# A change to a kernel

A Trainium2 kernel in Tile. Each change is traced through the code before it is run; then its result is given, and at the end why.

## The inputs

From the reference program:

~~~python
kernel_name = 'mk_seq_postln_d1_jaxref_r8_3449e5'
~~~

The reference program's inputs, by name, type and shape:

~~~text
L0_attn_x: float32 [2, 1024, 256]
L0_attn_Wq: float32 [256, 256]
L0_attn_Wk: float32 [256, 64]
L0_attn_Wv: float32 [256, 64]
L0_attn_Wo: float32 [256, 256]
L0_ffn_router_w: float32 [8, 256]
L0_ffn_gate_up_proj: float32 [8, 256, 1024]
L0_ffn_down_proj: float32 [8, 512, 256]
L0_ffn_shared_gate_w: float32 [256, 512]
L0_ffn_shared_up_w: float32 [256, 512]
L0_ffn_shared_down_w: float32 [512, 256]
~~~

## The kernel

This version passes the check below. Parts that the changes do not touch are left out, as marked.

~~~python
from contextlib import ExitStack
import concourse.bass as bass
import concourse.tile as tile
from concourse import mybir
from concourse.bass import ts
from concourse.masks import make_identity
from concourse._compat import with_exitstack
F32 = mybir.dt.float32
I32 = mybir.dt.int32
AF = mybir.ActivationFunctionType
ALU = mybir.AluOpType
AX = mybir.AxisListType
PSUM = bass.MemoryType.PSUM
P = 128
N_HEAD = 16
N_KV = 4
REP = N_HEAD // N_KV
HD = 16
PAD = 32
ROW_POS = 0
ROW_MAX = 1
ROW_HEAD = 16
EPS = 1e-5
MASKED = -3.0e38
LEAD = 10
MANUAL = {
# ... lines 27 to 32 left out
def alibi_slopes():
    start = 2.0 ** (-(2.0 ** (-(4 - 3))))
    return [start * start**i for i in range(N_KV)]
# ... lines 36 to 51 left out
):
    nc = tc.nc
    B, T, C = x.shape
    E, _, F2 = gate_up.shape
    FF = F2 // 2
    KC = C // P
    FC = FF // P
    QT = T // P
    NTT = B * QT
    TB = 512
    TPB = TB // P
    HALF = N_KV // 2
    OWN = 2
    NO = NTT - OWN
    QU = 4
    QP = P // QU
    SLOTS = E * OWN * P
    MORE = NO * P
    ROW = C + 4
    NUM, WT = C, C + 1
    GROUPS = [(0, QT), (QT + TPB, TPB), (QT, TPB)]
# ... lines 73 to 75 left out
    const = ctx.enter_context(tc.tile_pool(name="const", bufs=1))
    stat = ctx.enter_context(tc.tile_pool(name="stat", bufs=4))
    attn_scope = ExitStack()
    acon = attn_scope.enter_context(tc.tile_pool(name="acon", bufs=1))
    xs = const.tile([P, NTT, ROW], F32, tag="xs", name="xs")
    wq_raw = acon.tile([P, KC, C], F32, tag="wq_raw", name="wq_raw")
    wk_raw = acon.tile([P, KC, N_KV * HD], F32, tag="wk_raw", name="wk_raw")
    wv_sb = acon.tile([P, KC, N_KV * HD], F32, tag="wv", name="wv_sb")
    wo_sb = acon.tile([P, KC, C], F32, tag="wo", name="wo_sb")
    rw_raw = acon.tile([E, C], F32, tag="rw_raw", name="rw_raw")
# ... lines 86 to 93 left out
    sh_gu = const.tile([P, KC, F2], F32, tag="sh_gu", name="sh_gu")
    sh_d = const.tile([P, FC, C], F32, tag="sh_d", name="sh_d")
    mnegs = []
    for i in range(2):
        m = acon.tile([P, REP, N_KV, PAD], F32, tag=f"mneg{i}", name=f"mneg{i}")
        nc.gpsimd.memset(m, 0.0)
        mnegs.append(m)
    ident = const.tile([P, P], F32, tag="ident", name="ident")
    make_identity(nc, ident)
    neg_half = const.tile([P, 1], F32, tag="neg_half", name="neg_half")
    nc.gpsimd.memset(neg_half, -0.5)
    wq_r = acon.tile([P, KC, REP, N_KV, HD], F32, tag="wq_r", name="wq_r")
    wk_pad = acon.tile([P, KC, N_KV, PAD], F32, tag="wk_pad", name="wk_pad")
# ... lines 107 to 117 left out
    rowsel = acon.tile([P, 2], F32, tag="rowsel", name="rowsel")
    qbias = acon.tile([P, 1], F32, tag="qbias", name="qbias")
    slopes = acon.tile([P, N_KV], F32, tag="slopes", name="slopes")
# ... lines 121 to 127 left out
    kaug = acon.tile([P, T], F32, tag="kaug", name="kaug")
# ... lines 129 to 132 left out
    causal = acon.tile([P, P], F32, tag="causal", name="causal")
# ... lines 134 to 144 left out
    for b in range(B):
        v = acon.tile([P, QT, N_KV, PAD], F32, tag=f"v{b}", name=f"v_{b}")
# ... lines 147 to 149 left out
    iota_e = const.tile([P, E], F32, tag="iota_e", name="iota_e")
# ... lines 151 to 153 left out
    ones = const.tile([P, P], F32, tag="ones", name="ones")
    nc.gpsimd.memset(ones, 1.0)
    before = const.tile([P, P], F32, tag="before", name="before")
# ... lines 157 to 165 left out
    hot = const.tile([P, NTT, E], F32, tag="hot", name="hot")
    top = const.tile([P, NTT], F32, tag="top", name="top")
    first_e = const.tile([P, NTT], F32, tag="first_e", name="first_e")
    rank_f = const.tile([P, NTT], F32, tag="rank_f", name="rank_f")
    slots = const.tile([P, NTT], I32, tag="slots", name="slots")
    slots2 = const.tile([P, NTT], I32, tag="slots2", name="slots2")
    cum = const.tile([P, NTT + 1, E], F32, tag="cum", name="cum")
    nc.gpsimd.memset(cum[:, 0], 0.0)
    more_e = const.tile([P, NO * QU], I32, tag="more_e", name="more_e")
    how_many = const.tile([P, 1], I32, tag="how_many", name="how_many")
    x1T = const.tile([P, KC, NTT * P], F32, tag="x1T", name="x1T")
    rwT = acon.tile([P, KC, E], F32, tag="rwT", name="rwT")
    logits = const.tile([P, NTT, E], F32, tag="logits", name="logits")
# ... lines 179 to 182 left out
    more_xt = more_x.rearrange("(n p) c -> p n c", p=P)
# ... lines 184 to 187 left out
    def layernorm(t):
        st = stat.tile([P, nc.vector.BN_STATS_DIM], F32, tag="bn", name="bn")
        mv = stat.tile([P, nc.vector.BN_AGGR_DIM], F32, tag="mv", name="mv")
        rstd = stat.tile([P, 1], F32, tag="rstd", name="rstd")
        nc.vector.bn_stats(st, t)
        nc.vector.bn_aggr(mv, st)
        nc.vector.tensor_scalar_add(rstd, mv[:, 1:2], EPS)
        nc.gpsimd.tensor_tensor(rstd, rstd, neg_half, ALU.pow)
        return lambda: nc.vector.tensor_scalar(
            t, t, mv[:, 0:1], rstd, ALU.subtract, ALU.mult
        )
    def scatter(to, rows, index, last, group):
        inst = nc.gpsimd.indirect_dma_start(
            out=to,
            out_offset=bass.IndirectOffsetOnAxis(ap=index, axis=0),
            in_=rows,
            in_offset=None,
            bounds_check=last,
            oob_is_err=False,
        )
        tc.declare_no_dep(inst.ins, group=group, reason="rows differ")
        tc.add_to_no_dep_group(group, inst.ins)
    def scatter_x(tt):
        scatter(slot_x, xs[:, tt, :], slots[:, tt : tt + 1], SLOTS - 1, "x")
    def scatter_more(tt):
        scatter(more_x, xs[:, tt, :], slots2[:, tt : tt + 1], MORE - 1, "more")
    with (
        tc.tile_pool(name="xT", bufs=1) as xTp,
        tc.tile_pool(name="qk", bufs=2) as qkp,
        tc.tile_pool(name="probT", bufs=4) as ptp,
        tc.tile_pool(name="rowmax", bufs=2) as mp,
        tc.tile_pool(name="y", bufs=2) as yp,
        tc.tile_pool(name="rt", bufs=1) as rtp,
        tc.tile_pool(name="sh", bufs=1) as shp,
        tc.tile_pool(name="ps_st", bufs=6, space=PSUM) as ps_st,
        tc.tile_pool(name="ps_y", bufs=1, space=PSUM) as ps_y,
        tc.tile_pool(name="ps_m", bufs=1, space=PSUM) as ps_m,
        tc.manual_schedule(engines=MANUAL),
    ):
        qT, kT, xT = {}, {}, {}
        def pj_tile(name):
            return ps_m.tile([P, 512], F32, tag="m", name=name)
        def own_tiles(b, xTb):
            xT[b] = xTb
            kT[b] = qkp.tile([P, T], F32, tag="kT", name=f"kT_{b}")
            qT[b] = qkp.tile([P, REP, T], F32, tag="qT", name=f"qT_{b}")
        def other_rows(b, i, copy):
            copy(qT[b][:, :, i : i + 512], qbias.unsqueeze(2).broadcast_to([P, REP, 512]))
        def project(dst, b, w, cols):
            for c in range(KC):
                nc.tensor.matmul(
                    dst, lhsT=w(c), rhs=xT[b][:, c, cols], start=(c == 0), stop=(c == KC - 1)
                )
        def wq_of(m):
            return lambda c: wq_r[:, c, 2 * m : 2 * m + 2].rearrange("p r g d -> p (r g d)")
        def wk_of(c):
            return wk_pad[:, c].rearrange("p g d -> p (g d)")
        def bank(name):
            return ps_st.tile([P, 512], F32, tag="st", name=name)
        def turn_x(b, i):
            if b not in xT:
                xTb = ptp.tile([P, KC, T], F32, tag="pT", name=f"xT_{b}")
                own_tiles(b, xTb)
                for j in range(0, T, 512):
                    other_rows(b, j, nc.gpsimd.tensor_copy)
            for c in range(KC):
                tp = bank("xtp")
                for j in range(4):
                    nc.tensor.transpose(tp[:, ts(j, P)], xs[:, b * QT + i + j, ts(c, P)], ident)
                nc.scalar.copy(xT[b][:, c, i * P : (i + 4) * P], tp)
# ... lines 258 to 273 left out
        def do_q(b, i):
            cols = slice(i * P, (i + 4) * P)
            stage = ptp.tile([P, N_KV, 512], F32, tag="pT", name="q_all")[:, :2]
# ... lines 277 to 292 left out
        def projections():
            pieces = []
            for h, after in zip(halves, [*halves[1:], None]):
                if h != halves[0]:
                    pieces.append((14, lambda h=h: do_kv(*h)))
                if after:
                    pieces.append((4, lambda h=after: turn_x(*h)))
                pieces.append((14, lambda h=h: do_q(*h)))
            return pieces
        def first_projections():
            own_tiles(0, xTp.tile([P, KC, T], F32, tag="xT", name="xT_0"))
# ... lines 304 to 308 left out
            for c in range(KC):
                tp = bank("xtp0")
                for j in range(4):
                    nc.tensor.transpose(tp[:, ts(j, P)], xs[:, j, ts(c, P)], ident)
                nc.scalar.copy(xT[0][:, c, cols], tp)
            other_rows(0, 0, nc.scalar.copy)
            other_rows(0, 512, nc.gpsimd.tensor_copy)
# ... lines 316 to 319 left out
        def s_units(b, qt):
            units, done = [], 0
            while done <= qt:
                n = 4 if qt + 1 - done >= 4 else 2 if qt + 1 - done >= 2 else 1
                units = [(r, 4 // n, done, n) for r in range(0, REP, 4 // n)] + units
                done += n
            return [(b, qt, *u) for u in units]
        rowmax, parts = {}, {}
        def start_s(unit, h, j):
            b, qt, r0, nr, key, n = unit
            if (b, qt) not in rowmax:
# ... lines 331 to 333 left out
                rowmax[b, qt] = (
                    mp.tile([P, N_KV, REP, P], F32, tag="diag", name="diag"),
                    mp.tile([P, N_KV, REP, 4], F32, tag="past", name="past", bufs=6),
                )
                parts[b, qt] = {qt: 0}
            if key != qt:
                parts[b, qt].setdefault(key, len(parts[b, qt]))
            g = h * HALF + j
            rows = slice(g * PAD, (g + 1) * PAD)
            sp = bank("s_ps")
            return sp, [
                lambda r=r: nc.tensor.matmul(
                    sp[:, r * n * P : (r + 1) * n * P],
                    lhsT=qT[b][rows, r0 + r, ts(qt, P)],
                    rhs=kT[b][rows, key * P : (key + n) * P],
                    start=True,
                    stop=True,
                )
                for r in range(nr)
            ]
        def end_s(unit, h, sp, last):
            b, qt, r0, nr, key, n = unit
            diag, past = rowmax[b, qt]
# ... lines 357 to 371 left out
            for j in range(HALF):
                to, block = diag[:, h * HALF + j, heads], sp[j][:, :, past_n * P :]
                if j == 0:
                    bound = causal.unsqueeze(1).broadcast_to([P, nr, P])
                    nc.vector.tensor_tensor(to, block, bound, ALU.min)
                else:
                    nc.scalar.copy(to, block)
            if r0 + nr < REP or not last:
                return
            nc.gpsimd.affine_select(
# ... lines 382 to 389 left out
            for g in range(N_KV):
                chores.append(
                    (
                        slot + (1 if slot < 0 else 2),
                        (b, qt),
                        lambda g=g: nc.vector.tensor_reduce(
                            past[:, g, :, 0], diag[:, g], AX.X, ALU.max, negate=True
                        ),
# ... lines 398 to 400 left out
        def join_maxima(b, qt):
            for c in [c for c in chores if c[1] == (b, qt)]:
                chores.remove(c)
                c[2]()
            past = rowmax.pop((b, qt))[1]
            nc.vector.tensor_reduce(
                mnegs[qt % 2][:, :, :, ROW_MAX].rearrange("p r g -> p g r"),
                past[:, :, :, : len(parts[b, qt])],
                AX.X,
                ALU.min,
            )
        def spread_maxima(b, qt):
            mT = ps_m.tile([P, REP, P], F32, tag="m", name="mT")
            for r in range(REP):
                nc.tensor.transpose(
                    mT[:, r, :], mnegs[qt % 2][:, r].rearrange("p g d -> p (g d)"), ident
                )
            q = mp.tile([P, REP, P], F32, tag="qS", name="qS")
            nc.vector.tensor_add(q, qT[b][:, :, ts(qt, P)], mT)
            qS[b, qt] = q
            with_chore.add(slot)
        probs, yTs = {}, {}
        def start_t(b, qt, kt, h, j):
            g = h * HALF + j
            rows = slice(g * PAD, (g + 1) * PAD)
            tp = bank("t_ps")
            return tp, [
                lambda: nc.tensor.matmul(
                    tp,
                    lhsT=kT[b][rows, ts(kt, P)],
                    rhs=qS[b, qt][rows].rearrange("p r q -> p (r q)"),
                    start=True,
                    stop=True,
                )
            ]
        def end_t(b, qt, kt, h, tp):
            if (b, qt, kt) not in probs:
                if kt == qt:
                    p = ptp.tile([P, N_KV, 512], F32, tag="pD", name="pD", bufs=2)
                else:
                    p = ptp.tile([P, N_KV, 512], F32, tag="pT", name="pT")
# ... lines 442 to 457 left out
            )
            at(
                slot + (3 + h if qt >= 3 else 1),
                lambda: nc.scalar.activation(p, p, AF.Exp),
            )
        def product(b, qt, kt, start, stop, part=None):
            cols = slice(0, 512) if part is None else ts(part, 256)
            p = probs[b, qt, kt] if part == 0 else probs.pop((b, qt, kt))
            if start and part != 1:
                yTs[b, qt] = ps_y.tile([P, 512], F32, tag="y", name="yT")
            for g in range(N_KV):
                nc.tensor.matmul(
                    yTs[b, qt][g * PAD : (g + 1) * PAD, cols],
                    lhsT=vs[b][:, kt, g, :],
                    rhs=p[:, g, cols],
                    start=start and part != 1,
                    stop=stop and part != 0,
                )
            if stop and part != 0:
                posts.append([slot + (2 if s_queue and slot % 2 else 1), finish(b, qt)])
                posts[-1].append(next(posts[-1][1]))
        def small_tile(shape, name):
            if bursts_left:
                return ps_m.tile(shape, F32, tag="m", name=name)
            return ps_st.tile(shape, F32, tag="st", name=name)
        def finish(b, qt):
            tt = b * QT + qt
            y_raw = yp.tile([P, REP, P], F32, tag="y_raw", name="y_raw")
            y_n = yp.tile([P, N_KV, REP, HD], F32, tag="y_n", name="y_n")
            y_nT = yp.tile([P, KC, P], F32, tag="y_nT", name="y_nT")
# ... lines 488 to 493 left out
            rs = stat.tile([P, REP, N_KV], F32, tag="rs", name="rs")
# ... lines 495 to 499 left out
            )
            yield 1, 2 if s_queue else 1
            tp = small_tile([P, KC, P], "ytp")
            for c in range(KC):
# ... lines 504 to 514 left out
            with_chore.add(slot)
            norm = [lambda: norm.append(layernorm(xs[:, tt, :C]))]
            def go_on():
                if norm:
                    norm.pop()()
            if s_queue:
                with_chore.add(slot + 1)
                at(slot + 1, go_on)
                at(slot + 3, go_on)
                yield 1, 4
            else:
                go_on()
                go_on()
# ... lines 528 to 545 left out
        def route(k, spread):
            t0, n = GROUPS[k]
            k0 = sum(g[1] for g in GROUPS[:k])
            full = [P, n, E]
            ts_ = slice(t0, t0 + n)
# ... lines 551 to 564 left out
            for t in range(n):
                if spread and t % 2 == 0:
                    yield 0, 1
                nc.vector.tensor_add(cum[:, k0 + t + 1], cum[:, k0 + t], hot[:, t0 + t])
# ... lines 569 to 575 left out
            nc.tensor.matmul(
                rank2, lhsT=before, rhs=hot_.rearrange("p t e -> p (t e)"), start=True, stop=False
            )
            nc.tensor.matmul(
                rank2,
                lhsT=ones,
                rhs=cum[:, k0 : k0 + n].rearrange("p t e -> p (t e)"),
                start=False,
                stop=True,
            )
            place_f = rtp.tile([P, QT, E], F32, tag="place_f", name="place_f")[:, :n]
            slot_f = rtp.tile([P, QT], F32, tag="slot_f", name="slot_f")[:, :n]
            past_f = rtp.tile([P, QT], F32, tag="past_f", name="past_f")[:, :n]
# ... lines 589 to 592 left out
            nc.vector.tensor_scalar(
                past_f, rank_, float(OWN * P), float(SLOTS), ALU.is_ge, ALU.mult
            )
            nc.vector.tensor_scalar(first_, first_, float(E), float(OWN * P), ALU.add, ALU.mult)
            nc.vector.tensor_add(slot_f, rank_, first_)
            nc.vector.tensor_add(slot_f, slot_f, past_f)
# ... lines 599 to 603 left out
        def shared_pieces(tb):
            h = []
            def gate_and_up(f):
                if not h:
                    while chores:
                        chores.pop(0)[2]()
                    h.append(mp.tile([P, FC, TB], F32, tag="diag", name="h_sh"))
                gu = [bank("gu_sh") for k in range(2)]
                for k in range(2):
                    for c in range(KC):
                        col = k * FF + f * P
                        nc.tensor.matmul(
                            gu[k],
                            lhsT=sh_gu[:, c, col : col + P],
                            rhs=x1T[:, c, ts(tb, TB)],
                            start=(c == 0),
                            stop=(c == KC - 1),
                        )
                th = shp.tile([P, TB], F32, tag="th", name="th")
                nc.scalar.activation(th, gu[0], AF.Tanh, scale=0.5)
                nc.vector.scalar_tensor_tensor(
                    h[0][:, f], th, 1.0, gu[0], ALU.add, ALU.mult
                )
                nc.vector.scalar_tensor_tensor(
                    h[0][:, f], h[0][:, f], 0.5, gu[1], ALU.mult, ALU.mult
                )
            def down(i):
                dp = bank("dp_sh").rearrange("p (j c) -> p j c", c=C)
                for j in range(2):
                    for f in range(FC):
                        nc.tensor.matmul(
                            dp[:, j],
                            lhsT=h[0][:, f, ts(i + j, P)],
                            rhs=sh_d[:, f, :],
# ... lines 638 to 640 left out
                for j in range(2):
                    tt = tb * TPB + i + j
                    z = shp.tile([P, C], F32, tag="z", name="z_sh", bufs=2)
                    nc.vector.tensor_add(z, xs[:, tt, :C], dp[:, j])
                    nc.sync.dma_start(out=z_dram[ts(tt, P), :], in_=z)
            return [lambda f=f: gate_and_up(f) for f in range(FC)] + [
                lambda i=i: down(i) for i in range(0, TPB, 2)
            ]
        order = [(0, qt) for qt in range(QT)] + [(1, qt) for qt in reversed(range(QT))]
        steps, first = [], {}
        for b, qt in order:
            first[b, qt] = len(steps)
            steps += [(b, qt, kt) for kt in [qt, *range(qt)]]
        s_queue = [u for b, qt in order for u in s_units(b, qt)]
        slot = 0
        deferred, posts, products = [], [], []
        half = False
        chores, with_chore = [], set()
        seen, routed = set(), 0
        bursts_left = True
        tail = [p for tb in (0, 1, 3) for p in shared_pieces(tb)]
        def at(when, what):
            deferred.append((when, what))
        def run(*bursts):
            bursts = [list(m) for m in bursts]
            while any(bursts):
                for m in bursts:
                    for mm in m[:1]:
                        mm()
                    del m[:1]
        def after_burst():
            for d in [d for d in deferred if d[0] <= slot]:
                deferred.remove(d)
                d[1]()
        def advance(p):
            p[2] = next(p[1], None)
            if p[2] is None:
                posts.remove(p)
            else:
                p[0] = slot + p[2][1]
        def pieces(room, many=False):
            while True:
                for p in posts:
                    if p[0] <= slot and p[2][0] <= room:
                        if p[2][0] and not many:
                            room = 0
                        advance(p)
                        break
                else:
                    return
        def maxima():
            n = 0
            for k in order:
                if slot == 2 * first[k] - 4:
                    join_maxima(*k)
                if slot == 2 * first[k] - 3:
                    spread_maxima(*k)
                    n += 1
            return n
        def start_route(spread):
            nonlocal routed
            if routed < len(GROUPS):
                t0, k = GROUPS[routed]
                if seen.issuperset(range(t0, t0 + k)):
                    posts.append([slot + 1, route(routed, spread)])
                    posts[-1].append(next(posts[-1][1]))
                    routed += 1
        def chore():
            if slot not in with_chore and chores and chores[0][0] <= slot:
                chores.pop(0)[2]()
        def next_product():
            nonlocal half
            if not products or products[0][0] > slot:
                return False
            args = products[0][1]
            free = not (
                any(p[0] <= slot + 1 and p[2][0] for p in posts)
                or any(slot + 1 == 2 * n - 3 for n in first.values())
                or (len(products) > 1 and products[1][0] <= slot + 1)
            )
            if half:
                product(*products.pop(0)[1], part=1)
                half = False
                return False
            if free and (slot % 2 or not args[4]) and len(s_queue) > 1:
                product(*args, part=0)
                half = True
            else:
                product(*products.pop(0)[1])
            return True
        def gap(room):
            nonlocal slot
            after_burst()
            start_route(True)
            full = next_product()
            if maxima() or (full and len(posts) < 2):
                room = 0
            pieces(room)
            chore()
            slot += 1
        def wide_gap():
            nonlocal slot
            after_burst()
            start_route(False)
            if products and products[0][0] <= slot + 1:
                product(*products.pop(0)[1])
            if not maxima():
# ... lines 748 to 757 left out
        def last_gap():
            nonlocal slot
            slot += 1
            after_burst()
            start_route(False)
            while products:
                product(*products.pop(0)[1])
            pieces(4, many=True)
            if tail:
                tail.pop(0)()
            slot += 1
        first_projections()
        rps = ps_m.tile([P, KC, E], F32, tag="m", name="rps")
# ... lines 771 to 773 left out
        fill = projections()
        total = left = sum(p[0] for p in fill)
        slot = -LEAD
        for k in range(LEAD):
# ... lines 778 to 780 left out
            for h in range(2):
                end_s(unit, h, [sp for sp, _ in sps[h]], h == 1)
            while fill and left * LEAD > total * (LEAD - 1 - k):
                left -= fill[0][0]
                fill.pop(0)[1]()
            gap(0)
        nc.sync.dma_start(out=sh_gu[:, :, :FF], in_=sh_gate.rearrange("(c p) f -> p c f", p=P))
        nc.sync.dma_start(out=sh_gu[:, :, FF:], in_=sh_up.rearrange("(c p) f -> p c f", p=P))
        nc.sync.dma_start(out=sh_d, in_=sh_down.rearrange("(c p) n -> p c n", p=P))
        empty = shp.tile([P, ROW], F32, tag="th", name="empty")
        nc.gpsimd.memset(empty, 0.0)
        nc.gpsimd.memset(empty[:, NUM : NUM + 1].bitcast(I32), NTT * P)
        for to in (slot_xt, more_xt):
            n = to.shape[1]
            nc.sync.dma_start(out=to, in_=empty.unsqueeze(1).broadcast_to([P, n, ROW]))
        for n, (b, qt, kt) in enumerate(steps):
            last = n + 1 == len(steps) or steps[n + 1][:2] != (b, qt)
            made = []
            if kt != qt:
                made.append((2 * n + 2, (b, qt, kt, kt == 0, False)))
            if last:
                ready = max(2 * n + 2, 2 * first[b, qt] + (7 if qt >= 3 else 4))
                made.append((ready, (b, qt, qt, qt == 0, True)))
            if s_queue:
                unit = s_queue.pop(0)
                for h in range(2):
                    t, s = [], []
                    for j in range(HALF):
                        t.append(start_t(b, qt, kt, h, j))
                        s.append(start_s(unit, 1 - h, j))
                    run(t[0][1], s[0][1], t[1][1], s[1][1])
                    end_t(b, qt, kt, h, [tp for tp, _ in t])
# ... lines 813 to 815 left out
                    gap(6)
            else:
                t = [[start_t(b, qt, kt, h, j) for j in range(HALF)] for h in range(2)]
                run(*[m for hs in t for _, m in hs])
# ... lines 820 to 822 left out
                wide_gap()
        bursts_left = False
        while products or posts or routed < len(GROUPS):
            last_gap()
        after_burst()
# ... lines 828 to 830 left out
    with (
        tc.tile_pool(name="wgu", bufs=1) as wgup,
        tc.tile_pool(name="zt", bufs=1) as zp,
        tc.tile_pool(name="h", bufs=2) as hp,
        tc.tile_pool(name="act", bufs=2) as actp,
        tc.tile_pool(name="slot", bufs=4) as slp,
        tc.tile_pool(name="ps_gu", bufs=2, space=PSUM) as ps_gu,
        tc.tile_pool(name="ps_d", bufs=2, space=PSUM) as ps_d,
        tc.tile_pool(name="ps_t", bufs=2, space=PSUM) as ps_t,
        tc.tile_pool(name="rt2", bufs=1) as rtp,
        tc.manual_schedule(engines=MANUAL),
    ):
        def load(e, tag="", bufs=4, place=None):
            if place is None:
                gu = wgup.tile([P, KC, F2], F32, tag=f"wgu{tag}", name="wgu", bufs=bufs)
                d = wgup.tile([P, FC, C], F32, tag=f"wd{tag}", name="wd", bufs=bufs)
            else:
                gu, d = place
            if isinstance(e, int):
                e = slice(e, e + 1)
            nc.sync.dma_start(out=gu, in_=gate_up[e].rearrange("e (c p) f -> p (e c) f", p=P))
            nc.sync.dma_start(out=d, in_=down[e].rearrange("e (c p) n -> p (e c) n", p=P))
            return gu, d
        zts = []
        for i in range(4):
            z = zp.tile([P, OWN, C], F32, tag=f"zt{i}", name=f"zt{i}")
            nc.gpsimd.memset(z, 0.0)
            zts.append(z)
        def place_more():
            upto = rtp.tile([P, E, E], F32, tag="upto", name="upto")
# ... lines 861 to 870 left out
            def iota(n, step, base, name):
                t = rtp.tile([P, n], F32, tag=name, name=name)
                nc.gpsimd.iota(
                    t,
                    [[step, n]],
                    base=base,
                    channel_multiplier=0,
                    allow_small_or_imprecise_dtypes=True,
                )
                return t
            NQ = NO * QU
            starts = iota(NQ, QP, OWN * P, "starts")
            number = iota(NQ, 1, 0, "number")
            own = iota(E, OWN * P, 0, "own")
            count = ps_t.tile([P, E], F32, tag="t", name="count")
            nc.tensor.matmul(count, lhsT=ones, rhs=cum[:, NTT], start=True, stop=True)
            n_e = rtp.tile([P, E], F32, tag="n_e", name="n_e")
            many = rtp.tile([P, E, NQ], F32, tag="many", name="many")
            ends = rtp.tile([P, E], F32, tag="ends", name="ends")
            begin = rtp.tile([P, E], F32, tag="begin", name="begin")
            pairs = rtp.tile([P, E, E], F32, tag="pairs", name="pairs")
            further = rtp.tile([P, E], F32, tag="further", name="further")
            jump = rtp.tile([P, NTT], F32, tag="jump", name="jump")
            past_f = rtp.tile([P, NTT], F32, tag="past_f", name="past_f")
            place_f = rtp.tile([P, NTT, E], F32, tag="place_a", name="place_a")
            nc.vector.tensor_copy(n_e, count)
            shape = [P, E, NQ]
            nc.vector.tensor_tensor(
                many,
                n_e.unsqueeze(2).broadcast_to(shape),
                starts.unsqueeze(1).broadcast_to(shape),
                ALU.is_gt,
            )
            nc.vector.tensor_reduce(begin, many, AX.X, ALU.add)
            nc.vector.tensor_mul(pairs, upto, begin.unsqueeze(1).broadcast_to([P, E, E]))
            nc.vector.tensor_reduce(ends, pairs, AX.X, ALU.add)
            nc.vector.tensor_sub(begin, ends, begin)
            nc.vector.tensor_scalar(
                further, begin, float(QP), float(-OWN * P), ALU.mult, ALU.add
            )
            nc.vector.tensor_sub(further, further, own)
# ... lines 912 to 916 left out
            nc.vector.tensor_add(jump, jump, first_e)
            nc.vector.tensor_scalar(past_f, rank_f, float(OWN * P), None, ALU.is_lt)
            nc.vector.tensor_scalar_mul(past_f, past_f, float(2 * (SLOTS + MORE)))
            nc.vector.tensor_add(jump, jump, past_f)
            nc.vector.tensor_copy(slots2, jump)
            past_e = rtp.tile([P, NQ, E], F32, tag="many", name="past_e")
            tile_f = rtp.tile([P, NQ], F32, tag="tile_f", name="tile_f")
# ... lines 924 to 932 left out
            nc.vector.tensor_copy(more_e, tile_f)
            nc.vector.tensor_copy(how_many, ends[:, E - 1 : E])
        def shared(tb):
            xin = x1T[:, :, ts(tb, TB)]
            h = hp.tile([P, FC, TB], F32, tag="h", name="h")
            for f in range(FC):
                gp = ps_gu.tile([P, TB], F32, tag="g", name="gp")
                up = ps_gu.tile([P, TB], F32, tag="u", name="up")
                for dst, off in ((gp, 0), (up, FF)):
                    for c in range(KC):
                        nc.tensor.matmul(
                            dst,
                            lhsT=sh_gu[:, c, off + f * P : off + (f + 1) * P],
                            rhs=xin[:, c, :],
                            start=(c == 0),
                            stop=(c == KC - 1),
                        )
                sg = actp.tile([P, TB], F32, tag="sg", name="sg")
                nc.scalar.activation(sg, gp, AF.Silu)
                nc.vector.tensor_mul(h[:, f, :], sg, up)
            return h
        def shared_down(tb, h):
            for i in range(TPB):
                dp = ps_d.tile([P, C], F32, tag="d", name="dp")
                for f in range(FC):
                    nc.tensor.matmul(
                        dp,
                        lhsT=h[:, f, ts(i, P)],
                        rhs=sh_d[:, f, :],
                        start=(f == 0),
                        stop=(f == FC - 1),
                    )
                tt = tb * TPB + i
                z = actp.tile([P, C], F32, tag="z", name="z")
                nc.vector.tensor_add(z, xs[:, tt, :C], dp)
                nc.sync.dma_start(out=z_dram[ts(tt, P), :], in_=z)
        def fetch(w, queue=nc.scalar):
            row = slp.tile([P, many[w], ROW], F32, tag="row", name="row", bufs=6)
            x = slot_xt[:, w * OWN : (w + 1) * OWN] if w < E else more_xt[:, :1]
            queue = queue if w < E else nc.sync
            queue.dma_start(out=row, in_=x)
            return row
        def gather_z(z, row, n):
            for i in range(n):
                nc.gpsimd.indirect_dma_start(
                    out=z[:, i],
                    out_offset=None,
                    in_=z_dram,
                    in_offset=bass.IndirectOffsetOnAxis(
                        ap=row[:, i, NUM : NUM + 1].bitcast(I32), axis=0
                    ),
                    bounds_check=NTT * P - 1,
                    oob_is_err=False,
                )
            return z
        def weigh(row, n):
            for i in range(n):
                nc.vector.tensor_scalar_mul(
                    row[:, i, :C], row[:, i, :C], row[:, i, WT : WT + 1]
                )
        def turn(row, n):
            tp = ps_t.tile([P, KC, n, P], F32, tag="t", name="xtp")
            for i in range(n):
                for c in range(KC):
                    nc.tensor.transpose(tp[:, c, i, :], row[:, i, ts(c, P)], ident)
            xT = slp.tile([P, KC, n * P], F32, tag="xT", name="slot_xT", bufs=2)
            nc.scalar.copy(xT, tp.rearrange("p c n q -> p c (n q)"))
            return xT
        def norm_and_store(row, z, n, dps):
            last = []
            for i in range(n):
                dp = dps(i)
                nc.vector.tensor_add(z[:, i], z[:, i], dp)
                last.append(layernorm(z[:, i]))
            for i in range(n):
                last[i]()
                scatter(
                    out.flatten_outer_dims(),
                    z[:, i],
                    row[:, i, NUM : NUM + 1].bitcast(I32),
                    NTT * P - 1,
                    "out",
                )
        def gate_and_up(xT, e, between=None):
            h = hp.tile([P, FC, OWN * P], F32, tag="h", name="slot_h")
            for f in range(0, FC, 2):
                gp = ps_gu.tile([P, 2, OWN * P], F32, tag="g", name="gp")
                up = ps_gu.tile([P, 2, OWN * P], F32, tag="u", name="up")
                for dst, off in ((gp, 0), (up, FF)):
                    for j in range(2):
                        for c in range(KC):
                            col = off + (f + j) * P
                            nc.tensor.matmul(
                                dst[:, j],
                                lhsT=ws[e][0][:, c, col : col + P],
                                rhs=xT[:, c, :],
                                start=(c == 0),
                                stop=(c == KC - 1),
                            )
                sg = actp.tile([P, 2, OWN * P], F32, tag="sg", name="sg")
                nc.scalar.activation(sg, gp, AF.Silu)
                nc.vector.tensor_mul(h[:, f : f + 2], sg, up)
                if f == 0 and between:
                    between()
            return h
        def down_and_norm(row, z, h, e):
            def dps(i):
                dp = ps_d.tile([P, C], F32, tag="d", name="dp")
                for f in range(FC):
                    nc.tensor.matmul(
                        dp,
                        lhsT=h[:, f, ts(i, P)],
                        rhs=ws[e][1][:, f, :],
                        start=(f == 0),
                        stop=(f == FC - 1),
                    )
                return dp
            norm_and_store(row, z, OWN, dps)
        def gate_and_up_more(xT, ws):
            gp = ps_gu.tile([P, FF], F32, tag="g", name="gp")
            up = ps_gu.tile([P, FF], F32, tag="u", name="up")
            for dst, off in ((gp, 0), (up, FF)):
                for c in range(KC):
                    for k, (gu_q, _) in enumerate(ws):
                        nc.tensor.matmul(
                            dst[ts(k, QP)],
                            lhsT=xT[:, c, ts(k, QP)],
                            rhs=gu_q[:, c, off : off + FF],
                            start=(c == 0),
                            stop=(c == KC - 1),
                        )
            sg = actp.tile([P, FF], F32, tag="sg", name="sg")
            nc.scalar.activation(sg, gp, AF.Silu)
            h = slp.tile([P, FF], F32, tag="more_h", name="more_h", bufs=2)
            nc.vector.tensor_mul(h, sg, up)
            return h
        def turn_h(h):
            tp = ps_t.tile([P, FC, P], F32, tag="t", name="htp")
            for f in range(FC):
                nc.tensor.transpose(tp[:, f, :], h[:, ts(f, P)], ident)
            hT = slp.tile([P, FC, P], F32, tag="hT", name="slot_hT", bufs=2)
            nc.scalar.copy(hT, tp)
            return hT
        def down_and_norm_more(row, z, hT, ws):
            def dps(i):
                dp = ps_d.tile([P, C], F32, tag="d", name="dp")
                for f in range(FC):
                    for k, (_, d_q) in enumerate(ws):
                        nc.tensor.matmul(
                            dp[ts(k, QP)],
                            lhsT=hT[:, f, ts(k, QP)],
                            rhs=d_q[:, f, :],
                            start=(f == 0),
                            stop=(f == FC - 1),
                        )
                return dp
            norm_and_store(row, z, 1, dps)
        def weights_of(j, k):
            e = nc.values_load(
                more_e[0:1, j * QU + k : j * QU + k + 1],
                engines=(mybir.EngineType.SP,),
                min_val=0,
                max_val=E - 1,
                skip_runtime_bounds_check_because="a count of at most E, bounded by E - 1",
            )
            return load(bass.ds(e, 1), f"{k}", 1)
        ws = {e: load(e) for e in range(3)}
        h = shared(2)
        works = [*range(E - 1), E, E - 1]
        many = {w: OWN if w < E else 1 for w in works}
        rows = {e: fetch(e, nc.sync) for e in range(2)}
        ws[3] = load(3)
        for i in range(2):
            d = sh_gu[:, i].rearrange("p (f c) -> p f c", f=FC)
            ws[4 + i] = load(4 + i, place=(x1T[:, :, ts(i, F2)], d))
        shared_down(2, h)
        zs, xTs, hTs, quarters = {}, {}, {}, []
        again = list(range(NTT))
        def begin(w):
            zs[w] = gather_z(zts[w % 4], rows[w], many[w])
        def down_of(w):
            if w < E:
                down_and_norm(rows[w], zs[w], hTs[w], w)
            else:
                down_and_norm_more(rows[w], zs[w], hTs[w], quarters)
        weigh(rows[0], OWN)
        begin(0)
        xTs[0] = turn(rows[0], OWN)
        for i, w in enumerate(works):
            if i + 2 < len(works):
                v = works[i + 2]
                rows[v] = fetch(v)
            if i + 1 < len(works):
                weigh(rows[works[i + 1]], many[works[i + 1]])
            if w < E:
                between = (lambda: down_of(E)) if w == works[-1] else None
                hTs[w] = gate_and_up(xTs[w], w, between)
            else:
                h = gate_and_up_more(xTs[w], quarters)
            if i < 2:
                ws[6 + i] = load(6 + i)
            if 0 < i <= QU:
                quarters.append(weights_of(0, i - 1))
            if i + 1 < len(works):
                xTs[works[i + 1]] = turn(rows[works[i + 1]], many[works[i + 1]])
            if i > 0 and works[i - 1] != E:
                down_of(works[i - 1])
            if w == E:
                hTs[w] = turn_h(h)
            if i + 1 < len(works):
                begin(works[i + 1])
            if i == 0:
                place_more()
            k = 4 if i == 0 else 3
            for tt in again[:k]:
                scatter_more(tt)
            del again[:k]
        n = nc.values_load(
            how_many[0:1, 0:1],
            min_val=0,
            max_val=NO * QU,
            skip_runtime_bounds_check_because="a sum of quarters, at most NO * QU by their definition",
        )
        with tc.If(n > QU):
            for j in range(1, NO):
                quarters = [weights_of(j, k) for k in range(QU)]
                row = slp.tile([P, 1, ROW], F32, tag="more_row", name="row", bufs=1)
                nc.sync.dma_start(out=row, in_=more_xt[:, j : j + 1])
                weigh(row, 1)
                z = gather_z(zts[1 + j % 2], row, 1)
                h = gate_and_up_more(turn(row, 1), quarters)
                down_and_norm_more(row, z, turn_h(h), quarters)
        down_of(E - 1)
_INS = [
    "L0_attn_x",
    "L0_attn_Wq",
    "L0_attn_Wk",
    "L0_attn_Wv",
    "L0_attn_Wo",
    "L0_ffn_router_w",
    "L0_ffn_gate_up_proj",
# ... lines 1174 to 1178 left out
_OUTS = [((2, 1024, 256), "float32")]
def kernel(**inputs):
# ... lines 1181 to 1184 left out
    from concourse.bass_utils import run_bass_kernel_spmd as _run
    nc = _bacc.Bacc("TRN2", target_bir_lowering=False, num_devices=1)
    arrays, args = {}, []
    for name in _INS:
        a = _np.ascontiguousarray(inputs[name])
        arrays[f"in_{name}_dram"] = a
        args.append(
            nc.dram_tensor(
# ... lines 1193 to 1195 left out
    for i, (shape, dtype) in enumerate(_OUTS):
        dt = _mybir.dt.from_np(_np.dtype(dtype))
        args.append(nc.dram_tensor(f"out_{i}_dram", shape, dt, kind="ExternalOutput").ap())
    with _tile.TileContext(nc) as tc:
        attn_moe_postln_kernel(tc, *args)
    r = _run(nc, [arrays], core_ids=[0])
    got = tuple(r.results[0][f"out_{i}_dram"] for i in range(len(_OUTS)))
    return got[0]
~~~

## The check

Each version is built for the chip and then run in the instruction-level simulator with its race detector on. The run must end, and the outputs must be finite and agree with the reference within bounds. A version can fail by a data race, a semaphore race, a deadlock, NaN or inf, wrong values, a read of memory that it has not written, or a refusal by the build. The simulator fills memory that was never written with NaN and refuses most reads of bytes that still belong to an earlier tile. Tile gives a tile its slot at its first write; tiles of one tag take their slots in the order in which the code first writes them, while other ready work may be reordered; a deadlock over slots is found when the kernel is built.

## Change 1, to the kernel above

~~~diff
--- before.py
+++ after.py
@@ -951,8 +951,10 @@
                 nc.scalar.activation(sg, gp, AF.Silu)
                 nc.vector.tensor_mul(h[:, f, :], sg, up)
             return h
-        def shared_down(tb, h):
+        def shared_down(tb, h, between):
             for i in range(TPB):
+                if i == TPB // 2:
+                    between()
                 dp = ps_d.tile([P, C], F32, tag="d", name="dp")
                 for f in range(FC):
                     nc.tensor.matmul(
@@ -967,7 +969,7 @@
                 nc.vector.tensor_add(z, xs[:, tt, :C], dp)
                 nc.sync.dma_start(out=z_dram[ts(tt, P), :], in_=z)
         def fetch(w, queue=nc.scalar):
-            row = slp.tile([P, many[w], ROW], F32, tag="row", name="row", bufs=6)
+            row = slp.tile([P, OWN if w < E else 1, ROW], F32, tag="row", name="row", bufs=6)
             x = slot_xt[:, w * OWN : (w + 1) * OWN] if w < E else more_xt[:, :1]
             queue = queue if w < E else nc.sync
             queue.dma_start(out=row, in_=x)
@@ -998,13 +1000,9 @@
             xT = slp.tile([P, KC, n * P], F32, tag="xT", name="slot_xT", bufs=2)
             nc.scalar.copy(xT, tp.rearrange("p c n q -> p c (n q)"))
             return xT
-        def norm_and_store(row, z, n, dps):
+        def norm_and_store(row, z, n, dps, at_once=False):
             last = []
-            for i in range(n):
-                dp = dps(i)
-                nc.vector.tensor_add(z[:, i], z[:, i], dp)
-                last.append(layernorm(z[:, i]))
-            for i in range(n):
+            def store(i):
                 last[i]()
                 scatter(
                     out.flatten_outer_dims(),
@@ -1013,6 +1011,14 @@
                     NTT * P - 1,
                     "out",
                 )
+            for i in range(n):
+                dp = dps(i)
+                nc.vector.tensor_add(z[:, i], z[:, i], dp)
+                if i and at_once:
+                    store(i - 1)
+                last.append(layernorm(z[:, i]))
+            for i in range(n - 1 if at_once else 0, n):
+                store(i)
         def gate_and_up(xT, e, between=None):
             h = hp.tile([P, FC, OWN * P], F32, tag="h", name="slot_h")
             for f in range(0, FC, 2):
@@ -1047,7 +1053,7 @@
                         stop=(f == FC - 1),
                     )
                 return dp
-            norm_and_store(row, z, OWN, dps)
+            norm_and_store(row, z, OWN, dps, e == E - 1)
         def gate_and_up_more(xT, ws):
             gp = ps_gu.tile([P, FF], F32, tag="g", name="gp")
             up = ps_gu.tile([P, FF], F32, tag="u", name="up")
@@ -1098,15 +1104,20 @@
             return load(bass.ds(e, 1), f"{k}", 1)
         ws = {e: load(e) for e in range(3)}
         h = shared(2)
+        rows = {e: fetch(e, nc.sync) for e in range(2)}
+        ws[3] = load(3)
         works = [*range(E - 1), E, E - 1]
         many = {w: OWN if w < E else 1 for w in works}
-        rows = {e: fetch(e, nc.sync) for e in range(2)}
-        ws[3] = load(3)
+        zs, xTs, hTs, quarters = {}, {}, {}, []
+        def prepare(w):
+            xTs[w] = turn(rows[w], many[w])
+        def first_rows():
+            weigh(rows[0], OWN)
+            prepare(0)
+        shared_down(2, h, first_rows)
         for i in range(2):
             d = sh_gu[:, i].rearrange("p (f c) -> p f c", f=FC)
             ws[4 + i] = load(4 + i, place=(x1T[:, :, ts(i, F2)], d))
-        shared_down(2, h)
-        zs, xTs, hTs, quarters = {}, {}, {}, []
         again = list(range(NTT))
         def begin(w):
             zs[w] = gather_z(zts[w % 4], rows[w], many[w])
@@ -1115,9 +1126,26 @@
                 down_and_norm(rows[w], zs[w], hTs[w], w)
             else:
                 down_and_norm_more(rows[w], zs[w], hTs[w], quarters)
-        weigh(rows[0], OWN)
+        def rest_of_tiles():
+            n = nc.values_load(
+                how_many[0:1, 0:1],
+                min_val=0,
+                max_val=NO * QU,
+                skip_runtime_bounds_check_because="a sum of quarters, at most NO * QU",
+            )
+            with tc.If(n > QU):
+                for j in range(1, NO):
+                    ws = [weights_of(j, k) for k in range(QU)]
+                    row = slp.tile([P, 1, ROW], F32, tag="more_row", name="row", bufs=1)
+                    nc.sync.dma_start(out=row, in_=more_xt[:, j : j + 1])
+                    weigh(row, 1)
+                    z = gather_z(zts[1 + j % 2], row, 1)
+                    h = gate_and_up_more(turn(row, 1), ws)
+                    down_and_norm_more(row, z, turn_h(h), ws)
+        def end_of_tiles():
+            down_of(E)
+            rest_of_tiles()
         begin(0)
-        xTs[0] = turn(rows[0], OWN)
         for i, w in enumerate(works):
             if i + 2 < len(works):
                 v = works[i + 2]
@@ -1125,7 +1153,10 @@
             if i + 1 < len(works):
                 weigh(rows[works[i + 1]], many[works[i + 1]])
             if w < E:
-                between = (lambda: down_of(E)) if w == works[-1] else None
+                if w == works[-1]:
+                    between = end_of_tiles
+                else:
+                    between = lambda v=works[i + 1]: prepare(v)
                 hTs[w] = gate_and_up(xTs[w], w, between)
             else:
                 h = gate_and_up_more(xTs[w], quarters)
@@ -1133,8 +1164,8 @@
                 ws[6 + i] = load(6 + i)
             if 0 < i <= QU:
                 quarters.append(weights_of(0, i - 1))
-            if i + 1 < len(works):
-                xTs[works[i + 1]] = turn(rows[works[i + 1]], many[works[i + 1]])
+            if w == E:
+                prepare(works[i + 1])
             if i > 0 and works[i - 1] != E:
                 down_of(works[i - 1])
             if w == E:
@@ -1147,21 +1178,6 @@
             for tt in again[:k]:
                 scatter_more(tt)
             del again[:k]
-        n = nc.values_load(
-            how_many[0:1, 0:1],
-            min_val=0,
-            max_val=NO * QU,
-            skip_runtime_bounds_check_because="a sum of quarters, at most NO * QU by their definition",
-        )
-        with tc.If(n > QU):
-            for j in range(1, NO):
-                quarters = [weights_of(j, k) for k in range(QU)]
-                row = slp.tile([P, 1, ROW], F32, tag="more_row", name="row", bufs=1)
-                nc.sync.dma_start(out=row, in_=more_xt[:, j : j + 1])
-                weigh(row, 1)
-                z = gather_z(zts[1 + j % 2], row, 1)
-                h = gate_and_up_more(turn(row, 1), quarters)
-                down_and_norm_more(row, z, turn_h(h), quarters)
         down_of(E - 1)
 _INS = [
     "L0_attn_x",
~~~

### Trace

1. Hunks in order.
 - `shared_down(tb, h, between)`: calls `between()` at i = TPB // 2 = 2, between two `ps_d` tag "d" groups.
 - `fetch`: the row shape becomes `OWN if w < E else 1` in place of `many[w]`, tag "row", bufs 6.
 - `norm_and_store`: gains `at_once`, and the second loop becomes `store(i)`. It touches `last`, `z`, `row` and group "out".
 - `down_and_norm`: passes `e == E - 1`.
 - Setup: `rows` and `ws[3]` come before `works` and `many`; `prepare` and `first_rows` are new; loads 4 and 5 (into `x1T` and `sh_gu`) now follow `shared_down`.
 - `rest_of_tiles` and `end_of_tiles`: the `tc.If` block becomes a function.
 - Loop: `prepare(works[i+1])` moves into `gate_and_up` after f = 0, and `end_of_tiles` is used for the last work. The old turn and the old If are removed. Tags "xT", "t", "g", "u", "more_row", "wgu0".. and "wd0".. are touched.

2. Does every name exist before use? `fetch(0)` and `fetch(1)` run before `many`, but `fetch` now reads only `OWN` and `E`. `first_rows` calls `prepare(0)`, which reads `many[0]`, `rows[0]` and `xTs`; `shared_down(2, h, first_rows)` stands after all of them. `end_of_tiles` reads `down_of` and `rest_of_tiles`, both defined before the loop. In `rest_of_tiles`, `ws = [...]` is local; `weights_of` calls `load`, which does not read `ws`, and the two `_more` functions take it as an argument. `gate_and_up` keeps the outer dictionary. Names are sound.

3. How many works are there? Loads 0..2, 3, 4..5 and 6..7 give E = 8, so `works` is 0..6, 8, 7. The output shape (2, 1024, 256) gives QT = 8, NTT = 16, NO = 14, KC = 2.

4. `shared_down` by hand. i = 0 and 1 write dp, z and the store. At i = 2, `weigh(rows[0], 2)` runs on VectorE and four transposes fill one `ps_t` tile of 2·2·128 = 512 fp32, one bank; ScalarE copies it to xT. Could a queue cycle form? `rows[0]` arrives by the sync queue ahead of `ws[3]` and the z stores, so VectorE's wait for it depends on no later z. The third z waits for the first z's store, already issued. No cycle. `weigh` changes only `:C`; `NUM` at column C stays for the gather. `begin(0)` still follows all z stores that `shared_down` writes.

5. Are loads 4 and 5 safe later? They overwrite `x1T` and `sh_gu[:, i]`, whose last readers are `shared(2)`'s matmuls, earlier in the code. `shared_down` reads only `h`, `sh_d` and `xs`. `ws[4]` is first read at i = 4. Closed.

6. Early turns. At i = 0, `weigh(rows[1])` precedes `gate_and_up(xTs[0], 0, between)`. After f = 0, `prepare(1)` writes the second xT slot while `xTs[0]` remains live for f = 2 onward. At i = 3, `prepare(4)` needs the slot of `xTs[2]`, whose readers, the matmuls of work 2, were all issued at i = 2 on TensorE. Two slots suffice. At i = 6 `between` has v = 8: `rows[8]` was fetched at i = 5 and weighed at i = 6, and n = 1. The scatters are 4 at i = 0 and 3 at i = 1..4, 16 in all, before that fetch. At i = 7 (w = 8), `gate_and_up_more` reads `xTs[8]`, then `if w == E: prepare(works[i + 1])` makes `xTs[7]` in the slot left by `xTs[6]`. At i = 8 no prepare is made. Each work has exactly one turn. The default argument `v=works[i + 1]` fixes the work.

7. PSUM in the early turn: does it cut an accumulation group? `if f == 0 and between:` stands after both gp and up have run to `stop` and after the multiply into h, and `turn` uses `ps_t`. Groups are closed and banks are separate: g and u two each, d two, t two, eight banks.

8. The moved If, at i = 8 within work 7. Live across it, among others: `xTs[7]`, `h` of 7 (part written), `rows[7]`, `zts[3]` and `ws[7]`. Does anything inside take those bytes?
 - z: `zts[1 + j % 2]` is zts[2], zts[1], ...; work 7 has 7 % 4 = 3 and work 8 has zts[0]. Work 6 used zts[2], but `down_of(6)` was written at i = 7, so the gather is tracked against its scatter.
 - h: the block uses "more_h" and "hT", not "h".
 - row: "more_row", not "row".
 - Weights: tags "0".."3" with bufs 1; the old quarters are last read in `down_of(E)`, which `end_of_tiles` calls first.

9. xT inside the If: a deadlock over slots? Formerly `xTs[7]` was fully read before the block; now it stays live, so one of two slots is held for 13 turns. At j = 1 the new tile can take the slot of `xTs[8]`, last read at i = 7. At j = 2 it needs a slot again: j = 1's tile has been read by `gate_and_up_more`, and is free. A strict rotation would demand `xTs[7]`'s slot, released only after the block, and would jam. The printed rules give a slot at the first write; if it comes from a pool of free slots, not by turns, j = 2 reuses j = 1's slot. At j = 13 the state is the same. It closes on the free-pool allocation and keeps some risk.

10. Other tags in the block: gp and up of f = 0 are consumed before it, so "g" and "u" have free slots; "sg" likewise. After the block f = 2 allocates them again. `ps_d` and `ps_t` tiles are all consumed in sequence.

11. `how_many` is written by `place_more` at i = 0, and the values load is at i = 8. `place_more` is partly left out, but `nc.vector.tensor_copy(how_many, ...)` is printed. Closed.

12. `norm_and_store` with at_once, n = 2: i = 0 takes dp, add and appends `last[0]`; i = 1 takes dp, add, `store(0)`, appends `last[1]`; the final loop is range(1, 2), `store(1)`. Without at_once the final loop is range(0, n). Each row is stored once after its normalisation. In the old order, too, `down_of(7)`'s scatters followed the block's; the "out" group still covers scatters to different rows.

13. Order on z rows: the gather for 7 was begun at i = 7, and `down_of(7)` comes at the end after all of h. `down_of(8)` runs once: at i = 8 the condition `works[i - 1] != E` is false. Work 6 is done at i = 7. No work is lost.

14. Operands and space: no new engine or memory pairing appears. ScalarE copies fp32 from PSUM, legal for that engine as the Trainium skill's PSUM page states. No tile grows.

15. Weighing: no fault follows from the printed lines. The riskiest new access is the xT tile written inside the If while `xTs[7]` is live, closed by taking any free slot, with the turns of the block read in the same iteration. A slot deadlock is the likeliest failure if that were not so. The forecast is a pass.

Verdict before the run: it passes the check (chance of passing: 82 in 100).

### Result

The version deadlocked.

~~~text
DeadlockException: Deadlock detected!
Tile slot_xT_5041 (needed by I-5003, BassTileConditionalBlock from kernel.py::1136) is waiting for a slot of tag 'xT' of pool 'slot' (bufs=2); only 1 of that tag's slots is held (by slot_xT_4904), but this control-flow block can't start until as many are free as its body uses.
If the tiles on a line above must be live at the same time, raise bufs= for their tag or give some of them another tag.
  line 1215, in kernel: with _tile.TileContext(nc) as tc:
~~~

## Trying a fix

The message says that the `tc.If` block needs more free slots of tag "xT" (bufs=2) than remain while `slot_xT_4904` holds one. By the code's order that holder is `xTs[7]`: `prepare(works[i + 1])` makes it at i = 7, and `gate_and_up` still reads it for f = 2 after `between`. The block turns one row in each of 13 passes under the same tag, so its body uses both slots, and its start waits for a reader written after it. The line that sets this off is `between = end_of_tiles`. Step 9 reused slots tile by tile, but the block can't start until as many are free as its body uses. The repair here keeps one-row turns out of "xT". Tag "hT" also has two slots of a size that holds them, all released by the end of `down_of(E)`, so no memory is added.

~~~diff
--- before.py
+++ after.py
@@ -998,5 +998,6 @@
                 for c in range(KC):
                     nc.tensor.transpose(tp[:, c, i, :], row[:, i, ts(c, P)], ident)
-            xT = slp.tile([P, KC, n * P], F32, tag="xT", name="slot_xT", bufs=2)
+            tag = "xT" if n > 1 else "hT"
+            xT = slp.tile([P, KC, n * P], F32, tag=tag, name="slot_xT", bufs=2)
             nc.scalar.copy(xT, tp.rearrange("p c n q -> p c (n q)"))
             return xT
~~~

The block then uses no "xT" slot, and `xTs[7]` may stay live. Tag "hT" serves `xTs[8]` and `hTs[8]`, both read before the block, then one turned row and one `hT` per pass: two slots suffice even in rotation. The one-row tile is smaller than the `hT` tile, so no space is added. Tags "g", "u", "t", "d", "sg" and the quarter weights are consumed before the block. A hidden second fault is the remaining risk; a pass is likely. Chance of passing: 88 in 100.

The patched version passed the check.

The run confirms that moving one-row turns off tag "xT" clears the slot deadlock, and that nothing behind it fails the check; the patched version was not run on a chip. The patch cures the fault and keeps the change. It gives up some slack, since turned rows and `hT` tiles now share two slots. A tag used by the block alone is another place to mend.

## Why change 1 failed

The deciding rule comes from the message: "this control-flow block can't start until as many are free as its body uses". The body's demand of two "xT" slots is inferred from it.

In the kernel before change 1 the same `turn(row, 1)` stood in the If, but after the loop, when only `down_of(E - 1)` remained, which reads `hTs[7]` and no xT. That protected it.

On a chip. The build stops while the instructions are being ordered, so no program exists and nothing reaches a chip.

The trace in hindsight. Step 9 went wrong, and step 15 rests on it. It asked the right question, about a tile held "for 13 turns", and then closed it with "j = 2 reuses j = 1's slot". That assumed it is enough that slots are handed out one tile at a time inside the block, as in straight-line code. The printed code gave what was needed for the count: `bufs=2`, less the one slot that step 9 itself called held, leaves one for the whole body.

Step 8 had listed `xTs[7]` as live across the block, but its bullets compared z, h, row and weights only. The deciding steps that hold are 6, 7 and 10: one turn per work, eight PSUM banks, and other tags that are free at the block. The patched version's pass agrees with them.

To carry over. When a `tc.If` block moves into the middle of a computation, list each tile written before it and read after it but not used inside it, and for every tag the body shares with them check that bufs less the slots these tiles hold still covers what the whole body uses, not one trip at a time. That use is at most bufs slots, however many tiles the body makes: before change 1 the same 13 turns built with two.
